# A change to a kernel

A Trainium2 kernel in raw Bass. Each change is traced through the code before it is run; then its result is given, and at the end why.

## The inputs

The reference program's inputs, by name, type and shape:

~~~text
L0_attn_a_x: float32 [2, 2048, 256]
L0_attn_a_gamma: float32 [256]
L0_attn_a_w_qkva: float32 [768, 256]
L0_attn_b_W_q: float32 [256, 1024]
L0_attn_b_W_k: float32 [256, 1024]
L0_attn_b_W_v: float32 [256, 1024]
L0_attn_b_W_o: float32 [1024, 256]
L0_ffn_W1: float32 [1024, 256]
L0_ffn_b1: float32 [1024]
L0_ffn_W2: float32 [256, 1024]
L0_ffn_b2: float32 [256]
~~~

## The kernel

This version passes the check below. Parts that the changes do not touch are left out, as marked.

~~~python
import concourse.bass as bass
from concourse import mybir
from contextlib import ExitStack
FP32 = mybir.dt.float32
FP32R = mybir.dt.float32r
ALU = mybir.AluOpType
ACT = mybir.ActivationFunctionType
START = 1
P = 128
B, T, D = 2, 2048, 256
DC = D // P
BLK = 512
CH = BLK // P
NBLK = T // BLK
TILES = T // P
FF = 1024
FC = FF // P
H, DK = 16, 64
PAIRS = H // 2
SUB = 2 * P
NSUB = T // SUB
GP = 4
UNITS = NSUB * 4
QKVA = 3 * D
LN_EPS = 1e-5
RMS_EPS = 1e-12
def hybrid_kernel(nc, x_d, gamma_d, wqkva_d, wq_d, wk_d, wv_d, wo_d, w1_d, b1_d, w2_d, b2_d, out_d):
# ... lines 28 to 31 left out
    with outer:
        def sbuf(stack, name, shape, dtype=FP32):
            return stack.enter_context(nc.sbuf_tensor(name, shape, dtype))
        def semaphores(stack):
            used = []
            @stack.callback
            def _():
                with nc.Block() as block:
                    @block.gpsimd
                    def _(pool):
                        nums = sorted(s.num for s in used)
                        starts = [n for n in nums if n - 1 not in nums]
                        ends = [n + 1 for n in nums if n + 1 not in nums]
                        for first, end in zip(starts, ends):
                            pool.sem_clear(range(first, end))
                for s in used:
                    nc.release_semaphore(s)
            def sem(name):
                used.append(nc.alloc_semaphore(name))
                return used[-1]
# ... lines 52 to 55 left out
        ident = sbuf(outer, "ident", [P, P])
        wv_hi = sbuf(outer, "wv_hi", [P, DC, H * DK], FP32R)
        wv_lo = sbuf(outer, "wv_lo", [P, DC, H * DK], FP32R)
# ... lines 59 to 73 left out
        bank = [outer.enter_context(nc.psum_tensor(f"bank{i}", [P, BLK], FP32)) for i in range(8)]
        w1t_dram = nc.dram_tensor("w1t_scratch", (P, DC * FF), FP32, kind="Internal").ap()
        w2t_dram = nc.dram_tensor("w2t_scratch", (P, FC * D), FP32, kind="Internal").ap()
        wqk_dram = [nc.dram_tensor(f"wqk_{part}_scratch", (P, PAIRS, 2, DC * P), FP32, kind="Internal").ap()
                    for part in ("hi", "lo")]
        def start_counts(eng, *semaphores_of_eng):
            for s in semaphores_of_eng:
                for one in (s if isinstance(s, list) else [s]):
                    eng.sem_inc(one, START)
        def rows(b, i, c=0, n=1):
            return xres[:, bass.ds((i * CH + (b * TILES + c)) * D, n * D)]
        class LayerNorm:
# ... lines 86 to 97 left out
            def dve_statistics(self, dve, b, i, n):
                for c in range(CH):
                    nc.vector.bn_stats(ln_stats[:, b, c, :], rows(b, i, c)).then_inc(self.stats_done[b], 1)
                dve.wait_ge(self.stats_done[b], START + (n + 1) * CH)
                nc.vector.memset(ln_filler[:, :], 0.0)
                for c in range(CH):
                    nc.vector.bn_aggr(ln_moments[:, b, c, :], ln_stats[:, b, c, :]).then_inc(self.moments_done[b], 1)
            def pool_rstd(self, pool, b, n):
                pool.wait_ge(self.moments_done[b], START + (n + 1) * CH)
# ... lines 107 to 154 left out
        with ExitStack() as st:
# ... lines 156 to 188 left out
            XB, KV, AB, QB, YB = (0, 1), (2, 3), 4, 5, (6, 7)
            WAB, SUMB = (2, 3, 4), 6
            WT = 2 * DC * FF // BLK
# ... lines 192 to 296 left out
                def project(b, i, h):
                    if h == 0:
                        pe.wait_ge(ln.low_done[b], START + (i + 1) * DC)
                    other = 1 - b
                    for what, dst, part, ready in (("kv", KV[h], 1, kv_ready), ("a", AB, 2, a_ready), ("q", QB, 0, q_ready)):
                        if what == "kv":
                            pe.wait_ge(scan_done[other], START + (i + b) * DC - (DC - 1 - h if b else 0))
                        elif h:
                            pe.wait_ge((gate_done if what == "a" else y_done)[b], START + i * DC + 1)
                        else:
                            pe.wait_ge((gate_done if what == "a" else y_done)[other], START + (i + b) * DC)
                        for k in range(DC):
                            cols = slice(part * D + h * P, part * D + (h + 1) * P)
                            last = pe_split_product(bank[dst][:, :], wa_hi[:, k, cols], wa_lo[:, k, cols],
                                                    ln.xhi[:, b, k, :], ln.xlo[:, b, k, :], k, DC - 1)
                        last.then_inc(ready[b], 1)
# ... lines 313 to 482 left out
        def feed_forward(tag, stage, w1t, w2t, final):
            with ExitStack() as st:
# ... lines 485 to 496 left out
                XB, HB, OB = (0, 1), (2, 3), ((4, 5), (6, 7))
                LAG = 2
# ... lines 499 to 557 left out
                def _(pool):
                    start_counts(pool, b2_added)
                    def iteration(i, first, last):
                        for b in range(B):
                            if not (last and final):
                                ln.pool_rstd(pool, b, n0 + i + 1)
                            pool.wait_ge(ln.normalised[b], START + (n0 + i + 1) * CH)
                            nc.gpsimd.tensor_tensor(rows(b, i, 0, CH).rearrange("p (n d) -> p n d", d=D),
                                                    rows(b, i, 0, CH).rearrange("p (n d) -> p n d", d=D),
                                                    b2_sb[:, None, :].to_broadcast([P, CH, D]),
                                                    ALU.add).then_inc(b2_added[b], 1)
                            if first and not final:
                                for m in range(4):
                                    pool.wait_ge(raw_high, b * 4 + m + 1)
                                    nc.gpsimd.tensor_tensor(split_view(ring_lo, m), raw_view(m),
                                                            split_view(ring_hi, m).bitcast(FP32),
                                                            ALU.subtract).then_inc(raw_low, 1)
                    steps(iteration, lambda: None)(pool)
# ... lines 576 to 629 left out
                    def high(b, i, f):
                        act.wait_ge(gelu_done, START + i * (2 * FC) + b * FC + f + 1)
                        nc.scalar.copy(hid_hi[:, b, f, :], hidden[:, f % 4, :]).then_inc(hhigh_done, 1)
# ... lines 633 to 700 left out
        with ExitStack() as st:
            sem, sems = semaphores(st)
            causal = sbuf(st, "causal", [P, P])
            qt = sbuf(st, "qt", [P, PAIRS, B, 2, P])
            kt = sbuf(st, "kt", [P, PAIRS, B, 2, P])
            v_all = sbuf(st, "v_all", [P, 2, B, H * DK])
            krow = sbuf(st, "krow", [P, 2, 2, 4, P])
            urow = sbuf(st, "urow", [P, 2, 4, P])
            sc_a = sbuf(st, "sc_a", [P, 4, 4, P])
            sc_b = ln.xn[:, :, :, :].rearrange("p b c d -> p (b c d)").rearrange("p (k m t) -> p k m t", k=4, m=4)
            ut = sbuf(st, "ut", [P, 2, 4, P])
            o_sum = sbuf(st, "o_sum", [P, 2, 2, BLK])
            ot_hi = sbuf(st, "ot_hi", [P, 2, 4, P], FP32R)
            ot_lo = sbuf(st, "ot_lo", [P, 2, 4, P], FP32R)
            state = sbuf(st, "state", [P, 2, 2, 4, P])
# ... lines 716 to 719 left out
            u_ready, ut_done, os_done = sem("C_u"), sem("C_ut"), sem("C_os")
            d_ready, d_added = sem("C_d"), sem("C_da")
            o_ready, o_added, o_high, o_low = sem("C_o"), sem("C_oa"), sem("C_oh"), sem("C_ol")
            urow_ready, urow_done = sem("C_urp"), sem("C_urow")
            krow_ready, krow_done = sem("C_krp"), sem("C_krow")
            out_ready, x_added = sem("C_out"), sem("C_xadd")
            SB, CB = (0, 1, 2, 3), (4, 5, 6, 7)
            QKB = (SB[0], CB[0], SB[1], CB[1], CB[2], SB[2], CB[3], SB[3])
            VB = (SB[0], CB[0], SB[1], CB[1])
            XB = ((SB[0], CB[0]), (SB[1], CB[1]))
            n0 = 2 * NBLK
            LAST_STATE = UNITS - 2
            block = st.enter_context(nc.Block())
            def unit_of(j):
                return j // 4, j // 2 % 2, j % 2
            def norm_after(j):
                return j // 8 + 1 if j % 8 == 5 else None
            def qk_set(j):
                if j % 4 == 0:
                    return j // 2 + 1 if j < UNITS else None
                return (j + 1) // 2 if j % 4 == 3 and j + 1 < UNITS else None
            def v_set(j):
                if j % 4 == 1:
                    return j // 4 * 2 + 1
                return j // 4 * 2 + 2 if j % 4 == 2 and j + 2 < UNITS else None
            def half(h):
                return slice(h * DK, (h + 1) * DK)
            @block.sync
            def _(sp):
                for s in range(1, 2 * NSUB):
                    for pp in range(GP):
                        sp.wait_ge(qk_ready, 8 * (s - 1) + 2 * pp + 2)
                        p, cols = s % 2 * GP + pp, slice(pp * BLK, (pp + 1) * BLK)
                        for part, ring in ((0, ring_hi), (1, ring_lo)):
                            sp.dma_start(ring[:, cols].bitcast(FP32),
                                         wqk_dram[part][:, p, :, :].rearrange("p x c -> p (x c)"))\
                                .then_inc(slot_loaded[pp], 16)
                sp.wait_ge(v_ready, 4 * 2 * NSUB)
                sp.dma_start(wv_hi[:, :, :].rearrange("p a b -> p (a b)").bitcast(FP32), w1t_dram).then_inc(tern_loaded, 16)
                sp.dma_start(wv_lo[:, :, :].rearrange("p a b -> p (a b)").bitcast(FP32), w2t_dram).then_inc(tern_loaded, 16)
                for pp in range(GP):
                    sp.wait_ge(slot_loaded[pp], 32 * (2 * NSUB - 1))
                sp.wait_ge(tern_loaded, 32)
            @block.gpsimd
            def _(pool):
                nc.gpsimd.memset(state[:, :, :, :, :], 0.0).then_inc(state_zero, 1)
                nc.gpsimd.memset(causal[:, :], 1.0).then_inc(mask_zero, 1)
                pool.wait_ge(mask_zero, 1)
                nc.gpsimd.affine_select(out=causal[:, :], in_=causal[:, :], compare_op=ALU.is_ge, fill=0.0,
                                        base=0, pattern=[[1, P]], channel_multiplier=-1).then_inc(masks_done, 1)
                for j in range(UNITS + 1):
                    if j:
                        for g in range(2):
                            pool.wait_ge(o_high, 2 * (j - 1) + g + 1)
                            nc.gpsimd.tensor_tensor(ot_lo[:, g, :, :].rearrange("p m t -> p (m t)"), o_sum[:, (j - 1) % 2, g, :],
                                                    ot_hi[:, g, :, :].rearrange("p m t -> p (m t)").bitcast(FP32),
                                                    ALU.subtract).then_inc(o_low, 1)
                    if norm_after(j + 1):
                        for b in range(B):
                            ln.pool_rstd(pool, b, n0 + norm_after(j + 1))
            @block.tensor
            def _(pe):
                def project(s, banks_free):
                    n, hf = s // 2, s % 2
                    pe.wait_ge(ln.low_done[1], START + (n0 + n // 2 + 1) * DC)
                    for pp in range(GP):
                        if s:
                            pe.wait_ge(slot_loaded[pp], 32 * s)
                        for x, part in ((0, 1), (1, 0)):
                            banks_free(2 * pp + x)
                            dst = bank[QKB[2 * pp + x]][:, :].rearrange("p (b t) -> p b t", b=B)
                            for k in range(DC):
                                at = ((pp * 2 + part) * DC + k) * P
                                tok = slice(n % 2 * SUB, (n % 2 + 1) * SUB)
                                last = pe_split_product(dst, ring_hi[:, at:at + P], ring_lo[:, at:at + P],
                                                        ln.xhi[:, :, k, tok], ln.xlo[:, :, k, tok], k, DC - 1)
                            last.then_inc(qk_ready, 1)
                def values(s, banks, banks_free):
                    n, c = s // 2, s % 2
                    for b in range(B):
                        pe.wait_ge(ln.low_done[b], START + (n0 + n // 2 + 1) * DC)
                    for m in range(4):
                        b, part = m // 2, m % 2
                        banks_free(m)
                        tok = slice((n % 2 * 2 + c) * P, (n % 2 * 2 + c + 1) * P)
                        cols = slice(part * BLK, (part + 1) * BLK)
                        dst = bank[banks[m]][:, :]
                        for k in range(DC):
                            x_hi, x_lo = ln.xhi[:, b, k, tok], ln.xlo[:, b, k, tok]
                            nc.tensor.matmul(dst, x_hi, wv_hi[:, k, cols], start=(k == 0), stop=False)
                            nc.tensor.matmul(dst, x_hi, wv_lo[:, k, cols], start=False, stop=False)
                            last = nc.tensor.matmul(dst, x_lo, wv_hi[:, k, cols], start=False, stop=(k == DC - 1))
                        last.then_inc(v_ready, 1)
                def scores_of(j, keys, banks_free, ready):
                    n, c, hf = unit_of(j)
                    for g in range(2):
                        for m in range(4):
                            p, b = hf * GP + g * 2 + m // 2, m % 2
                            for h in range(2):
                                if m == 0:
                                    banks_free(2 * g + h)
                                last = nc.tensor.matmul(bank[SB[2 * g + h]][:, m * P:(m + 1) * P], keys(g, m, h),
                                                        qt[half(h), p, b, c, :], start=True, stop=True)
                                if m == 3:
                                    last.then_inc(ready, 1)
                def by_state(j):
                    n, c, hf = unit_of(j)
# ... lines 827 to 832 left out
                def u_by_scores(j):
                    for g in range(2):
                        pe.wait_ge(a_masked, 4 * j + 2 * g + 2)
                        for m in range(4):
                            for h in range(2):
                                last = nc.tensor.matmul(bank[CB[2 * g + h]][half(h), m * P:(m + 1) * P], krow[:, j % 2, g, m, half(h)],
                                                        sc_a[:, 2 * g + h, m, :], start=False, stop=True, skip_group_check=True)
                                if m == 3:
                                    last.then_inc(u_ready, 1)
                def state_change(j):
                    n, c, hf = unit_of(j)
                    for g in range(2):
                        pe.wait_ge(b_masked, 4 * j + g + 1)
                        pe.wait_ge(urow_done, 2 * j + g + 1)
                        for m in range(4):
                            p, b = hf * GP + g * 2 + m // 2, m % 2
                            for h in range(2):
                                k, u = krow[:, j % 2, g, m, half(h)], urow[:, g, m, half(h)]
                                v = v_all[:, c, b, p * P + h * DK:p * P + (h + 1) * DK]
                                dst = bank[SB[g]]
                                nc.tensor.matmul(dst[half(h), m * P + h * DK:m * P + (h + 1) * DK], k, k,
                                                 start=(m == 0), stop=True, skip_group_check=True)
                            for h in range(2):
                                k, u = krow[:, j % 2, g, m, half(h)], urow[:, g, m, half(h)]
                                v = v_all[:, c, b, p * P + h * DK:p * P + (h + 1) * DK]
                                last = nc.tensor.matmul(dst[half(h), m * P + (1 - h) * DK:m * P + (2 - h) * DK], u, v,
                                                        start=False, stop=True, skip_group_check=True)
                        last.then_inc(d_ready, 1)
                def o_by_scores(j):
                    n, c, hf = unit_of(j)
                    pe.wait_ge(v_done, 4 * (2 * n + c + 1))
                    pe.wait_ge(b_masked, 4 * (j + 1))
                    for g in range(2):
# ... lines 866 to 869 left out
                                                        v_all[:, c, b, p * P + h * DK:p * P + (h + 1) * DK],
                                                        sc_b[:, 2 * g + h, m, :], start=(m == 0), stop=True, skip_group_check=True)
                        last.then_inc(o_ready, 1)
                def transposes(src, banks, ready):
                    for g in range(2):
                        for m in range(4):
                            last = nc.tensor.transpose(bank[banks[g]][:, m * P:(m + 1) * P], src(g, m), ident[:, :])
                        last.then_inc(ready, 1)
                def out_product(j, to):
                    n, c, hf = unit_of(j)
                    for b in range(B):
                        for g in range(2):
                            pe.wait_ge(o_low, 2 * j + g + 1)
                            for e in range(2):
                                p, m = hf * GP + g * 2 + e, 2 * e + b
                                dst = bank[to][:, b * D:(b + 1) * D]
                                w = [x[:, p * D:(p + 1) * D] for x in (wo_hi, wo_lo)]
                                first, done = g == 0 and e == 0, g == 1 and e == 1
                                nc.tensor.matmul(dst, ot_hi[:, g, m, :], w[0], start=first, stop=False)
                                nc.tensor.matmul(dst, ot_hi[:, g, m, :], w[1], start=False, stop=False)
                                last = nc.tensor.matmul(dst, ot_lo[:, g, m, :], w[0], start=False, stop=done)
                    last.then_inc(out_ready, 1)
                def k_rows(j, banks):
                    n, c, hf = unit_of(j)
                    transposes(lambda g, m: kt[:, hf * GP + g * 2 + m // 2, m % 2, c, :], banks, krow_ready)
                def between(j):
                    if j >= 1:
                        def s_free(x):
                            if x < 2 and j - 1 < LAST_STATE:
                                pe.wait_ge(d_added, 2 * (j - 1) + x + 1)
                            elif x >= 2:
                                pe.wait_ge(o_added, 2 * (j - 1) + x - 1)
                    else:
                        def s_free(x):
                            pass
                    def free(bank_of):
                        if bank_of in CB:
                            if j < UNITS:
                                pe.wait_ge(os_done, 4 * j + CB.index(bank_of) + 1)
                        else:
                            s_free(SB.index(bank_of))
                    if qk_set(j) is not None:
                        s = qk_set(j)
                        project(s, lambda x: free(QKB[x]))
                        if j < LAST_STATE:
                            pe.wait_ge(ut_done, 4 * (j + 1))
                            pe.wait_ge(qk_done, 8 * s + 2)
                            transposes(lambda g, m: ut[:, g, m, :], (SB[0], CB[0]), urow_ready)
                        pe.wait_ge(qk_done, 8 * s + 3)
                        if j:
                            out_product(j - 1, SB[1])
                        pe.wait_ge(qk_done, 8 * (s + 1))
                        k_rows(j + 1, (CB[2], CB[3]))
                    else:
                        if v_set(j) is not None:
                            values(v_set(j), VB, lambda x: free(VB[x]))
                        if norm_after(j):
                            pe.wait_ge(v_done, 4 * (v_set(j) + 1) - 2)
                            ln.pe_transpose(pe, 0, n0 + norm_after(j), XB[0])
                            pe.wait_ge(v_done, 4 * (v_set(j) + 1))
                            ln.pe_transpose(pe, 1, n0 + norm_after(j), XB[1])
                        for x in (*SB[2:], *CB):
                            free(x)
                        if j < LAST_STATE:
                            pe.wait_ge(ut_done, 4 * (j + 1))
                            transposes(lambda g, m: ut[:, g, m, :], (SB[2], SB[3]), urow_ready)
                        if j:
                            out_product(j - 1, CB[2])
                        if v_set(j) is not None:
                            pe.wait_ge(v_done, 4 * (v_set(j) + 1))
                        if norm_after(j):
                            for b in range(B):
                                pe.wait_ge(ln.low_done[b], START + (n0 + norm_after(j) + 1) * DC)
                        if j + 1 < UNITS:
                            k_rows(j + 1, (CB[1], CB[3]))
                pe.wait_ge(state_zero, 1)
                values(0, (SB[3], CB[3], SB[2], CB[2]), lambda x: None)
                project(0, lambda x: pe.wait_ge(v_done, {4: 4, 5: 3, 6: 2, 7: 1}.get(x, 0)) if x >= 4 else None)
                pe.wait_ge(qk_done, 8)
                k_rows(0, (CB[2], CB[3]))
                for j in range(UNITS + 1):
                    if j < UNITS:
                        n, c, hf = unit_of(j)
                        pe.wait_ge(qk_done, 8 * (2 * n + hf + 1))
                        if j:
                            if j - 1 < LAST_STATE:
                                pe.wait_ge(urow_done, 2 * j)
                            if j > 1:
                                pe.wait_ge(x_added, j - 1)
                        scores_of(j, lambda g, m, h: kt[half(h), hf * GP + g * 2 + m // 2, m % 2, c, :], lambda x: None, a_ready)
                        pe.wait_ge(krow_done, 2 * (j + 1))
                        if j > 1:
                            pe.wait_ge(d_added, 2 * (j - 1))
                        by_state(j)
                    if j:
                        pe.wait_ge(ut_done, 4 * j)
                        scores_of(j - 1, lambda g, m, h: ut[half(h), g, m, :],
                                  lambda x: pe.wait_ge(a_masked, 4 * j + x + 1) if j < UNITS else None, b_ready)
                    if j < UNITS:
                        u_by_scores(j)
                    if j:
                        if j - 1 < LAST_STATE:
                            state_change(j - 1)
# ... lines 973 to 975 left out
            def _(act):
                def store_qk(s, x):
                    act.wait_ge(qk_ready, 8 * s + x + 1)
                    to = (kt, qt)[x % 2]
                    nc.scalar.copy(to[:, s % 2 * GP + x // 2, :, :, :].rearrange("p b c t -> p (b c t)"),
                                   bank[QKB[x]][:, :]).then_inc(qk_done, 1)
                def store_v(s, banks, m):
                    act.wait_ge(v_ready, 4 * s + m + 1)
                    nc.scalar.copy(v_all[:, s % 2, m // 2, m % 2 * BLK:(m % 2 + 1) * BLK], bank[banks[m]][:, :])\
                        .then_inc(v_done, 1)
                def high(j, g):
                    act.wait_ge(o_added, 2 * j + g + 1)
                    nc.scalar.copy(ot_hi[:, g, :, :].rearrange("p m t -> p (m t)"), o_sum[:, j % 2, g, :]).then_inc(o_high, 1)
                def store_rows(to, banks, ready, done, count):
                    for g in range(2):
                        act.wait_ge(ready, count + g + 1)
                        nc.scalar.copy(to(g), bank[banks[g]][:, :]).then_inc(done, 1)
                def store_k_rows(j, banks):
                    store_rows(lambda g: krow[:, j % 2, g, :, :].rearrange("p m t -> p (m t)"), banks, krow_ready, krow_done, 2 * j)
                for m in range(4):
                    store_v(0, (SB[3], CB[3], SB[2], CB[2]), m)
                for x in range(8):
                    store_qk(0, x)
                store_k_rows(0, (CB[2], CB[3]))
                for j in range(UNITS + 1):
                    if j < UNITS:
                        for x in range(4):
                            g, h = x // 2, x % 2
                            act.wait_ge(u_ready, 4 * j + x + 1)
                            nc.scalar.copy(ut[half(h), g, :, :].rearrange("p m t -> p (m t)"), bank[CB[x]][half(h), :])\
                                .then_inc(ut_done, 1)
                        for x in range(4):
                            g, h = x // 2, x % 2
                            nc.scalar.copy(o_sum[half(1 - h), j % 2, g, :], bank[CB[x]][half(1 - h), :]).then_inc(os_done, 1)
                    if qk_set(j) is not None:
                        for x in range(8):
                            store_qk(qk_set(j), x)
                            if j and x < 2:
                                high(j - 1, x)
                        if j < LAST_STATE:
                            store_rows(lambda g: urow[:, g, :, :].rearrange("p m t -> p (m t)"), (SB[0], CB[0]),
                                       urow_ready, urow_done, 2 * j)
                        store_k_rows(j + 1, (CB[2], CB[3]))
                    else:
                        for m in range(4):
                            if v_set(j) is not None:
                                store_v(v_set(j), VB, m)
                            if m < 2:
                                high(j - 1, m)
                        if norm_after(j):
                            for b in range(B):
                                ln.act_high(act, b, n0 + norm_after(j), XB[b])
                        if j < LAST_STATE:
                            store_rows(lambda g: urow[:, g, :, :].rearrange("p m t -> p (m t)"), (SB[2], SB[3]),
                                       urow_ready, urow_done, 2 * j)
                        if j + 1 < UNITS:
                            store_k_rows(j + 1, (CB[1], CB[3]))
            @block.vector
            def _(dve):
                def mask_scores(j, to, ready, masked):
                    for x in range(4):
                        dve.wait_ge(ready, 4 * j + x + 1)
                        nc.vector.tensor_tensor(to[:, x, :, :], bank[SB[x]][:, :].rearrange("p (m t) -> p m t", m=4),
                                                causal[:, None, :].to_broadcast([P, 4, P]), ALU.mult).then_inc(masked, 1)
                dve.wait_ge(masks_done, 1)
                dve.wait_ge(state_zero, 1)
                for j in range(UNITS + 1):
                    if j < UNITS:
                        mask_scores(j, sc_a, a_ready, a_masked)
                    if j:
                        n, c, hf = unit_of(j - 1)
                        mask_scores(j - 1, sc_b, b_ready, b_masked)
                        for g in range(2 if j - 1 < LAST_STATE else 0):
                            dve.wait_ge(d_ready, 2 * (j - 1) + g + 1)
                            dst = state[:, hf, g, :, :].rearrange("p m t -> p (m t)")
                            nc.vector.tensor_tensor(dst, bank[SB[g]][:, :], dst, ALU.add).then_inc(d_added, 1)
                        for g in range(2):
                            dve.wait_ge(o_ready, 2 * (j - 1) + g + 1)
                            dve.wait_ge(os_done, 4 * (j - 1) + 2 * g + 2)
                            dst = o_sum[:, (j - 1) % 2, g, :]
                            nc.vector.tensor_tensor(dst, bank[SB[2 + g]][:, :], dst, ALU.add).then_inc(o_added, 1)
                    if norm_after(j):
                        for b in range(B):
                            dve.wait_ge(ln.rstd_done[b], START + n0 + norm_after(j) + 1)
                            ln.dve_normalise(dve, b, norm_after(j) % NBLK, n0 + norm_after(j), ln_rstd)
                        for b in range(B):
                            ln.dve_low(dve, b, n0 + norm_after(j), XB[b])
                    if norm_after(j + 1):
                        if norm_after(j + 1) == NBLK:
                            dve.wait_ge(x_added, 8)
                        for b in range(B):
                            ln.dve_statistics(dve, b, norm_after(j + 1) % NBLK, n0 + norm_after(j + 1))
                    if j:
# ... lines 1069 to 1072 left out
                        if j > 1:
                            dve.wait_ge(x_added, j - 1)
                        nc.vector.tensor_tensor(rows_of, bank[to][:, :].rearrange("p (b d) -> p b d", b=B), rows_of,
                                                ALU.add).then_inc(x_added, 1)
        feed_forward("D", 3, w1t_again, w2t_again, True)
_INS = ["L0_attn_a_x", "L0_attn_a_gamma", "L0_attn_a_w_qkva", "L0_attn_b_W_q", "L0_attn_b_W_k", "L0_attn_b_W_v",
        "L0_attn_b_W_o", "L0_ffn_W1", "L0_ffn_b1", "L0_ffn_W2", "L0_ffn_b2"]
_OUTS = [((B, T, D), "float32")]
def kernel(**inputs):
# ... lines 1082 to 1087 left out
    for name in _INS:
        a = _np.ascontiguousarray(inputs[name])
        arrays[f"in_{name}_dram"] = a
        args.append(nc.dram_tensor(f"in_{name}_dram", a.shape, _mybir.dt.from_np(a.dtype), kind="ExternalInput").ap())
    for i, (shape, dtype) in enumerate(_OUTS):
        dt = _mybir.dt.from_np(_np.dtype(dtype))
        args.append(nc.dram_tensor(f"out_{i}_dram", shape, dt, kind="ExternalOutput").ap())
# ... lines 1095 to 1099 left out
~~~

## The check

Each version is built for the chip and then run in the instruction-level simulator with its race detector on. The run must end, and the outputs must be finite and agree with the reference within bounds. A version can fail by a data race, a semaphore race, a deadlock, NaN or inf, wrong values, a read of memory that it has not written, or a refusal by the build. The simulator fills memory that was never written with NaN and refuses most reads of bytes that still belong to an earlier tile.

## Change 1, to the kernel above

~~~diff
--- before.py
+++ after.py
@@ -76,6 +76,7 @@
         w2t_dram = nc.dram_tensor("w2t_scratch", (P, FC * D), FP32, kind="Internal").ap()
         wqk_dram = [nc.dram_tensor(f"wqk_{part}_scratch", (P, PAIRS, 2, DC * P), FP32, kind="Internal").ap()
                     for part in ("hi", "lo")]
+        rows_dram = {x: nc.dram_tensor(f"{x}_rows_scratch", (P, 4, 8 * 32), FP32, kind="Internal").ap() for x in ("k", "u")}
         def start_counts(eng, *semaphores_of_eng):
             for s in semaphores_of_eng:
                 for one in (s if isinstance(s, list) else [s]):
@@ -706,9 +707,12 @@
             v_all = sbuf(st, "v_all", [P, 2, B, H * DK])
             krow = sbuf(st, "krow", [P, 2, 2, 4, P])
             urow = sbuf(st, "urow", [P, 2, 4, P])
+            k32 = sbuf(st, "k32", [P, 4, 2, 4, 32])
             sc_a = sbuf(st, "sc_a", [P, 4, 4, P])
             sc_b = ln.xn[:, :, :, :].rearrange("p b c d -> p (b c d)").rearrange("p (k m t) -> p k m t", k=4, m=4)
             ut = sbuf(st, "ut", [P, 2, 4, P])
+            turned = sc_a[:, 0:2, :, :].rearrange("p a m t -> p (a m t)").rearrange("p (t g m d) -> p t g m d", t=4, g=2, m=4)
+            landed = sc_a[:, 2:4, :, :].rearrange("p a m t -> p (a m t)").rearrange("p (r g m d) -> p r g m d", r=4, g=2, m=4)
             o_sum = sbuf(st, "o_sum", [P, 2, 2, BLK])
             ot_hi = sbuf(st, "ot_hi", [P, 2, 4, P], FP32R)
             ot_lo = sbuf(st, "ot_lo", [P, 2, 4, P], FP32R)
@@ -720,8 +724,8 @@
             u_ready, ut_done, os_done = sem("C_u"), sem("C_ut"), sem("C_os")
             d_ready, d_added = sem("C_d"), sem("C_da")
             o_ready, o_added, o_high, o_low = sem("C_o"), sem("C_oa"), sem("C_oh"), sem("C_ol")
-            urow_ready, urow_done = sem("C_urp"), sem("C_urow")
-            krow_ready, krow_done = sem("C_krp"), sem("C_krow")
+            u_turned, u_saved, u_landed, urow_done = sem("C_uturned"), sem("C_usaved"), sem("C_uland"), sem("C_urow")
+            k_turned, k_saved, k_landed, krow_done = sem("C_kturned"), sem("C_ksaved"), sem("C_kland"), sem("C_krow")
             out_ready, x_added = sem("C_out"), sem("C_xadd")
             SB, CB = (0, 1, 2, 3), (4, 5, 6, 7)
             QKB = (SB[0], CB[0], SB[1], CB[1], CB[2], SB[2], CB[3], SB[3])
@@ -744,22 +748,51 @@
                 return j // 4 * 2 + 2 if j % 4 == 2 and j + 2 < UNITS else None
             def half(h):
                 return slice(h * DK, (h + 1) * DK)
+            def ring_of(ring, x, pp, pairs=1):
+                return ring[:, :].rearrange("p (n x c) -> p n x c", n=GP, x=2)[:, pp:pp + pairs, x, :]
             @block.sync
             def _(sp):
-                for s in range(1, 2 * NSUB):
-                    for pp in range(GP):
-                        sp.wait_ge(qk_ready, 8 * (s - 1) + 2 * pp + 2)
-                        p, cols = s % 2 * GP + pp, slice(pp * BLK, (pp + 1) * BLK)
+                def move(scratch, turned_tile, landed_tile, saved, landing, count):
+                    sp.dma_start(scratch, turned_tile.rearrange("p t g m d -> p t (g m d)")).then_inc(saved, 16)
+                    sp.wait_ge(saved, 16 * (count + 1))
+                    for t in range(4):
+                        sp.dma_start(landed_tile[t * 32:(t + 1) * 32, :, :, :, :].rearrange("p r g m d -> p r (g m d)"),
+                                     scratch.rearrange("(r p) t c -> t p r c", r=4)[t]).then_inc(landing, 16)
+                def move_k(j):
+                    sp.wait_ge(k_turned, 2 * (j + 1))
+                    move(rows_dram["k"], k32[:, :, :, :, :], k32[:, :, :, :, :], k_saved, k_landed, j)
+                def move_u(j):
+                    sp.wait_ge(u_turned, 2 * (j + 1))
+                    move(rows_dram["u"], turned, landed, u_saved, u_landed, j)
+                def load_weights(s, x):
+                    for pp in range(0, GP, 2):
+                        sp.wait_ge(qk_ready, 8 * (s - 1) + GP * (1 - x) + pp + 2)
+                        pair = slice(s % 2 * GP + pp, s % 2 * GP + pp + 2)
                         for part, ring in ((0, ring_hi), (1, ring_lo)):
-                            sp.dma_start(ring[:, cols].bitcast(FP32),
-                                         wqk_dram[part][:, p, :, :].rearrange("p x c -> p (x c)"))\
-                                .then_inc(slot_loaded[pp], 16)
-                sp.wait_ge(v_ready, 4 * 2 * NSUB)
-                sp.dma_start(wv_hi[:, :, :].rearrange("p a b -> p (a b)").bitcast(FP32), w1t_dram).then_inc(tern_loaded, 16)
-                sp.dma_start(wv_lo[:, :, :].rearrange("p a b -> p (a b)").bitcast(FP32), w2t_dram).then_inc(tern_loaded, 16)
-                for pp in range(GP):
-                    sp.wait_ge(slot_loaded[pp], 32 * (2 * NSUB - 1))
+                            sp.dma_start(ring_of(ring, x, pp, 2).bitcast(FP32), wqk_dram[part][:, pair, x, :])\
+                                .then_inc(slot_loaded[(1 - x) * 2 + pp // 2], 16)
+                move_k(0)
+                for x in (1, 0):
+                    load_weights(1, x)
+                for j in range(UNITS):
+                    if j < LAST_STATE:
+                        move_u(j)
+                    s = qk_set(j)
+                    if s is not None and s + 1 < 2 * NSUB:
+                        load_weights(s + 1, 1)
+                    if j + 1 < UNITS:
+                        move_k(j + 1)
+                    if s is not None and s + 1 < 2 * NSUB:
+                        load_weights(s + 1, 0)
+                    if j == UNITS - 3:
+                        sp.wait_ge(v_ready, 4 * 2 * NSUB)
+                        sp.dma_start(wv_hi[:, :, :].rearrange("p a b -> p (a b)").bitcast(FP32), w1t_dram).then_inc(tern_loaded, 16)
+                        sp.dma_start(wv_lo[:, :, :].rearrange("p a b -> p (a b)").bitcast(FP32), w2t_dram).then_inc(tern_loaded, 16)
+                for x in range(GP):
+                    sp.wait_ge(slot_loaded[x], 32 * (2 * NSUB - 1))
                 sp.wait_ge(tern_loaded, 32)
+                sp.wait_ge(k_landed, 64 * UNITS)
+                sp.wait_ge(u_landed, 64 * LAST_STATE)
             @block.gpsimd
             def _(pool):
                 nc.gpsimd.memset(state[:, :, :, :, :], 0.0).then_inc(state_zero, 1)
@@ -779,21 +812,23 @@
                             ln.pool_rstd(pool, b, n0 + norm_after(j + 1))
             @block.tensor
             def _(pe):
-                def project(s, banks_free):
+                def project(s, banks_free, after_keys=None):
                     n, hf = s // 2, s % 2
                     pe.wait_ge(ln.low_done[1], START + (n0 + n // 2 + 1) * DC)
-                    for pp in range(GP):
-                        if s:
-                            pe.wait_ge(slot_loaded[pp], 32 * s)
-                        for x, part in ((0, 1), (1, 0)):
-                            banks_free(2 * pp + x)
-                            dst = bank[QKB[2 * pp + x]][:, :].rearrange("p (b t) -> p b t", b=B)
+                    for x, part in ((0, 1), (1, 0)):
+                        for pp in range(GP):
+                            if s and pp % 2 == 0:
+                                pe.wait_ge(slot_loaded[x * 2 + pp // 2], 32 * s)
+                            banks_free(GP * x + pp)
+                            dst = bank[QKB[GP * x + pp]][:, :].rearrange("p (b t) -> p b t", b=B)
                             for k in range(DC):
                                 at = ((pp * 2 + part) * DC + k) * P
                                 tok = slice(n % 2 * SUB, (n % 2 + 1) * SUB)
                                 last = pe_split_product(dst, ring_hi[:, at:at + P], ring_lo[:, at:at + P],
                                                         ln.xhi[:, :, k, tok], ln.xlo[:, :, k, tok], k, DC - 1)
                             last.then_inc(qk_ready, 1)
+                        if x == 0 and after_keys:
+                            after_keys()
                 def values(s, banks, banks_free):
                     n, c = s // 2, s % 2
                     for b in range(B):
@@ -835,25 +870,25 @@
                         pe.wait_ge(a_masked, 4 * j + 2 * g + 2)
                         for m in range(4):
                             for h in range(2):
-                                last = nc.tensor.matmul(bank[CB[2 * g + h]][half(h), m * P:(m + 1) * P], krow[:, j % 2, g, m, half(h)],
+                                last = nc.tensor.matmul(bank[CB[2 * g + h]][half(h), m * P:(m + 1) * P],
+                                                        krow[:, j % 2, g, m, half(h)],
                                                         sc_a[:, 2 * g + h, m, :], start=False, stop=True, skip_group_check=True)
                                 if m == 3:
                                     last.then_inc(u_ready, 1)
                 def state_change(j):
                     n, c, hf = unit_of(j)
+                    pe.wait_ge(urow_done, 2 * (j + 1))
                     for g in range(2):
                         pe.wait_ge(b_masked, 4 * j + g + 1)
-                        pe.wait_ge(urow_done, 2 * j + g + 1)
                         for m in range(4):
                             p, b = hf * GP + g * 2 + m // 2, m % 2
                             for h in range(2):
-                                k, u = krow[:, j % 2, g, m, half(h)], urow[:, g, m, half(h)]
-                                v = v_all[:, c, b, p * P + h * DK:p * P + (h + 1) * DK]
+                                k = krow[:, j % 2, g, m, half(h)]
                                 dst = bank[SB[g]]
                                 nc.tensor.matmul(dst[half(h), m * P + h * DK:m * P + (h + 1) * DK], k, k,
                                                  start=(m == 0), stop=True, skip_group_check=True)
                             for h in range(2):
-                                k, u = krow[:, j % 2, g, m, half(h)], urow[:, g, m, half(h)]
+                                u = urow[:, g, m, half(h)]
                                 v = v_all[:, c, b, p * P + h * DK:p * P + (h + 1) * DK]
                                 last = nc.tensor.matmul(dst[half(h), m * P + (1 - h) * DK:m * P + (2 - h) * DK], u, v,
                                                         start=False, stop=True, skip_group_check=True)
@@ -870,11 +905,6 @@
                                                         v_all[:, c, b, p * P + h * DK:p * P + (h + 1) * DK],
                                                         sc_b[:, 2 * g + h, m, :], start=(m == 0), stop=True, skip_group_check=True)
                         last.then_inc(o_ready, 1)
-                def transposes(src, banks, ready):
-                    for g in range(2):
-                        for m in range(4):
-                            last = nc.tensor.transpose(bank[banks[g]][:, m * P:(m + 1) * P], src(g, m), ident[:, :])
-                        last.then_inc(ready, 1)
                 def out_product(j, to):
                     n, c, hf = unit_of(j)
                     for b in range(B):
@@ -889,9 +919,6 @@
                                 nc.tensor.matmul(dst, ot_hi[:, g, m, :], w[1], start=False, stop=False)
                                 last = nc.tensor.matmul(dst, ot_lo[:, g, m, :], w[0], start=False, stop=done)
                     last.then_inc(out_ready, 1)
-                def k_rows(j, banks):
-                    n, c, hf = unit_of(j)
-                    transposes(lambda g, m: kt[:, hf * GP + g * 2 + m // 2, m % 2, c, :], banks, krow_ready)
                 def between(j):
                     if j >= 1:
                         def s_free(x):
@@ -910,16 +937,10 @@
                             s_free(SB.index(bank_of))
                     if qk_set(j) is not None:
                         s = qk_set(j)
-                        project(s, lambda x: free(QKB[x]))
-                        if j < LAST_STATE:
-                            pe.wait_ge(ut_done, 4 * (j + 1))
-                            pe.wait_ge(qk_done, 8 * s + 2)
-                            transposes(lambda g, m: ut[:, g, m, :], (SB[0], CB[0]), urow_ready)
-                        pe.wait_ge(qk_done, 8 * s + 3)
-                        if j:
+                        def out_of_former():
+                            pe.wait_ge(qk_done, 8 * s + 3)
                             out_product(j - 1, SB[1])
-                        pe.wait_ge(qk_done, 8 * (s + 1))
-                        k_rows(j + 1, (CB[2], CB[3]))
+                        project(s, lambda x: free(QKB[x]), out_of_former if j else None)
                     else:
                         if v_set(j) is not None:
                             values(v_set(j), VB, lambda x: free(VB[x]))
@@ -930,9 +951,6 @@
                             ln.pe_transpose(pe, 1, n0 + norm_after(j), XB[1])
                         for x in (*SB[2:], *CB):
                             free(x)
-                        if j < LAST_STATE:
-                            pe.wait_ge(ut_done, 4 * (j + 1))
-                            transposes(lambda g, m: ut[:, g, m, :], (SB[2], SB[3]), urow_ready)
                         if j:
                             out_product(j - 1, CB[2])
                         if v_set(j) is not None:
@@ -940,24 +958,20 @@
                         if norm_after(j):
                             for b in range(B):
                                 pe.wait_ge(ln.low_done[b], START + (n0 + norm_after(j) + 1) * DC)
-                        if j + 1 < UNITS:
-                            k_rows(j + 1, (CB[1], CB[3]))
                 pe.wait_ge(state_zero, 1)
-                values(0, (SB[3], CB[3], SB[2], CB[2]), lambda x: None)
-                project(0, lambda x: pe.wait_ge(v_done, {4: 4, 5: 3, 6: 2, 7: 1}.get(x, 0)) if x >= 4 else None)
-                pe.wait_ge(qk_done, 8)
-                k_rows(0, (CB[2], CB[3]))
+                project(0, lambda x: None)
+                values(0, VB, lambda m: pe.wait_ge(qk_done, m + 1))
                 for j in range(UNITS + 1):
                     if j < UNITS:
                         n, c, hf = unit_of(j)
-                        pe.wait_ge(qk_done, 8 * (2 * n + hf + 1))
-                        if j:
-                            if j - 1 < LAST_STATE:
-                                pe.wait_ge(urow_done, 2 * j)
-                            if j > 1:
-                                pe.wait_ge(x_added, j - 1)
-                        scores_of(j, lambda g, m, h: kt[half(h), hf * GP + g * 2 + m // 2, m % 2, c, :], lambda x: None, a_ready)
-                        pe.wait_ge(krow_done, 2 * (j + 1))
+                        if j > 1:
+                            pe.wait_ge(x_added, j - 1)
+                        if j == 0:
+                            pe.wait_ge(v_done, 4)
+                        def pairs_ready(x):
+                            if x % 2 == 0:
+                                pe.wait_ge(qk_done, 8 * (2 * n + hf) + 6 + x)
+                        scores_of(j, lambda g, m, h: kt[half(h), hf * GP + g * 2 + m // 2, m % 2, c, :], pairs_ready, a_ready)
                         if j > 1:
                             pe.wait_ge(d_added, 2 * (j - 1))
                         by_state(j)
@@ -966,6 +980,7 @@
                         scores_of(j - 1, lambda g, m, h: ut[half(h), g, m, :],
                                   lambda x: pe.wait_ge(a_masked, 4 * j + x + 1) if j < UNITS else None, b_ready)
                     if j < UNITS:
+                        pe.wait_ge(krow_done, 2 * (j + 1))
                         u_by_scores(j)
                     if j:
                         if j - 1 < LAST_STATE:
@@ -976,8 +991,8 @@
             def _(act):
                 def store_qk(s, x):
                     act.wait_ge(qk_ready, 8 * s + x + 1)
-                    to = (kt, qt)[x % 2]
-                    nc.scalar.copy(to[:, s % 2 * GP + x // 2, :, :, :].rearrange("p b c t -> p (b c t)"),
+                    to = (kt, qt)[x // GP]
+                    nc.scalar.copy(to[:, s % 2 * GP + x % GP, :, :, :].rearrange("p b c t -> p (b c t)"),
                                    bank[QKB[x]][:, :]).then_inc(qk_done, 1)
                 def store_v(s, banks, m):
                     act.wait_ge(v_ready, 4 * s + m + 1)
@@ -986,22 +1001,31 @@
                 def high(j, g):
                     act.wait_ge(o_added, 2 * j + g + 1)
                     nc.scalar.copy(ot_hi[:, g, :, :].rearrange("p m t -> p (m t)"), o_sum[:, j % 2, g, :]).then_inc(o_high, 1)
-                def store_rows(to, banks, ready, done, count):
+                def store_rows(landed_tile, rows_tile, landing, count, done):
+                    act.wait_ge(landing, 64 * (count + 1))
                     for g in range(2):
-                        act.wait_ge(ready, count + g + 1)
-                        nc.scalar.copy(to(g), bank[banks[g]][:, :]).then_inc(done, 1)
-                def store_k_rows(j, banks):
-                    store_rows(lambda g: krow[:, j % 2, g, :, :].rearrange("p m t -> p (m t)"), banks, krow_ready, krow_done, 2 * j)
-                for m in range(4):
-                    store_v(0, (SB[3], CB[3], SB[2], CB[2]), m)
+                        nc.scalar.copy(rows_tile[:, g, :, :].rearrange("p m (r d) -> p m r d", r=4),
+                                       landed_tile[:, :, g, :, :].rearrange("p r m d -> p m r d")).then_inc(done, 1)
+                def store_u_rows(j):
+                    if j:
+                        act.wait_ge(d_ready, 2 * j)
+                    store_rows(landed, urow, u_landed, j, urow_done)
+                def store_k_rows(j):
+                    if j > 1:
+                        act.wait_ge(d_ready, 2 * (j - 1))
+                    store_rows(k32[:, :, :, :, :], krow[:, j % 2, :, :, :], k_landed, j, krow_done)
                 for x in range(8):
                     store_qk(0, x)
-                store_k_rows(0, (CB[2], CB[3]))
+                for m in range(4):
+                    store_v(0, VB, m)
+                store_k_rows(0)
                 for j in range(UNITS + 1):
                     if j < UNITS:
                         for x in range(4):
                             g, h = x // 2, x % 2
                             act.wait_ge(u_ready, 4 * j + x + 1)
+                            if x == 0 and 0 < j <= LAST_STATE:
+                                act.wait_ge(u_turned, 2 * j)
                             nc.scalar.copy(ut[half(h), g, :, :].rearrange("p m t -> p (m t)"), bank[CB[x]][half(h), :])\
                                 .then_inc(ut_done, 1)
                         for x in range(4):
@@ -1012,10 +1036,8 @@
                             store_qk(qk_set(j), x)
                             if j and x < 2:
                                 high(j - 1, x)
-                        if j < LAST_STATE:
-                            store_rows(lambda g: urow[:, g, :, :].rearrange("p m t -> p (m t)"), (SB[0], CB[0]),
-                                       urow_ready, urow_done, 2 * j)
-                        store_k_rows(j + 1, (CB[2], CB[3]))
+                            if x == 5 and j < LAST_STATE:
+                                store_u_rows(j)
                     else:
                         for m in range(4):
                             if v_set(j) is not None:
@@ -1026,19 +1048,36 @@
                             for b in range(B):
                                 ln.act_high(act, b, n0 + norm_after(j), XB[b])
                         if j < LAST_STATE:
-                            store_rows(lambda g: urow[:, g, :, :].rearrange("p m t -> p (m t)"), (SB[2], SB[3]),
-                                       urow_ready, urow_done, 2 * j)
-                        if j + 1 < UNITS:
-                            store_k_rows(j + 1, (CB[1], CB[3]))
+                            store_u_rows(j)
+                    if j + 1 < UNITS:
+                        store_k_rows(j + 1)
             @block.vector
             def _(dve):
                 def mask_scores(j, to, ready, masked):
                     for x in range(4):
                         dve.wait_ge(ready, 4 * j + x + 1)
+                        if x == 0 and to is sc_a and 0 < j <= LAST_STATE:
+                            dve.wait_ge(urow_done, 2 * j)
                         nc.vector.tensor_tensor(to[:, x, :, :], bank[SB[x]][:, :].rearrange("p (m t) -> p m t", m=4),
                                                 causal[:, None, :].to_broadcast([P, 4, P]), ALU.mult).then_inc(masked, 1)
+                def turn_keys(j):
+                    n, c, hf = unit_of(j)
+                    if j:
+                        dve.wait_ge(krow_done, 2 * j)
+                    for g in range(2):
+                        dve.wait_ge(qk_done, 8 * (2 * n + hf) + 2 * g + 2)
+                        first = hf * GP + g * 2
+                        nc.vector.transpose(k32[:, :, g, :, :],
+                                            kt[:, first:first + 2, :, c, :].rearrange("p n b (t i) -> p t (n b) i", i=32))\
+                            .then_inc(k_turned, 1)
+                def turn_u(j):
+                    dve.wait_ge(ut_done, 4 * (j + 1))
+                    for g in range(2):
+                        nc.vector.transpose(turned[:, :, g, :, :], ut[:, g, :, :].rearrange("p m (t i) -> p t m i", i=32))\
+                            .then_inc(u_turned, 1)
                 dve.wait_ge(masks_done, 1)
                 dve.wait_ge(state_zero, 1)
+                turn_keys(0)
                 for j in range(UNITS + 1):
                     if j < UNITS:
                         mask_scores(j, sc_a, a_ready, a_masked)
@@ -1049,11 +1088,16 @@
                             dve.wait_ge(d_ready, 2 * (j - 1) + g + 1)
                             dst = state[:, hf, g, :, :].rearrange("p m t -> p (m t)")
                             nc.vector.tensor_tensor(dst, bank[SB[g]][:, :], dst, ALU.add).then_inc(d_added, 1)
+                    if j < LAST_STATE:
+                        turn_u(j)
+                    if j:
                         for g in range(2):
                             dve.wait_ge(o_ready, 2 * (j - 1) + g + 1)
                             dve.wait_ge(os_done, 4 * (j - 1) + 2 * g + 2)
                             dst = o_sum[:, (j - 1) % 2, g, :]
                             nc.vector.tensor_tensor(dst, bank[SB[2 + g]][:, :], dst, ALU.add).then_inc(o_added, 1)
+                    if j + 1 < UNITS:
+                        turn_keys(j + 1)
                     if norm_after(j):
                         for b in range(B):
                             dve.wait_ge(ln.rstd_done[b], START + n0 + norm_after(j) + 1)
~~~

### Trace

1. The diff in order.
 - DRAM scratch `rows_dram` for "k" and "u", shape (128, 4, 256).
 - New tile `k32` (4*2*4*32*4 = 4096 B per partition); `turned` and `landed` alias `sc_a[:, 0:2]` and `sc_a[:, 2:4]`.
 - `krow_ready`/`urow_ready` go; `*_turned`, `*_saved`, `*_landed` come.
 - The sync program is rewritten: `move_k`, `move_u`, `load_weights`.
 - `project` does four keys, then four queries; `after_keys` is new.
 - `state_change` waits for both `urow_done` counts first; PE transposes, `k_rows` and their waits go.
 - Start order becomes `project(0)`, then `values(0, VB)`.
 - `scores_of` gets `pairs_ready`; the `krow_done` wait moves to before `u_by_scores`.
 - ScalarE: `store_qk` index, `store_rows`, waits on `d_ready` and `u_turned`.
 - VectorE: `turn_keys`, `turn_u`, and a `urow_done` wait before `sc_a`.

2. Space. The printed stage C tiles are causal 512, qt and kt 32768, v_all 16384, krow 8192, urow 4096, sc_a 8192, ut 4096, o_sum 8192, ot 8192, state 8192: 98816 B, and 102912 B with `k32`. The outer tiles are partly unprinted (ln, ring, wo and others), so no total can be formed. About 208 KiB per partition is usable by the Trainium skill's SBUF page. This stays a residual risk.

3. Is the transposed layout right? VectorE transposes 32x32 blocks only, as the Trainium skill says on its VectorE page. For `turn_u`, `turned[32q+i, t, g, m, d] = ut[32q+d, g, m, 32t+i]`. The save copies it to scratch. Then `landed_tile[t*32...]` takes `scratch.rearrange("(r p) t c -> t p r c", r=4)[t]`, so `landed[32t+i, r, g, m, d] = scratch[32r+i, t, gmd]`. The copy with `p m (r d)` gives row token 32t+i, dim 32r+d, which equals ut[32r+d, g, m, 32t+i]. For keys, `(n b)` merges strides 512 and 256 with b=2, and m = 2n+b matches `m // 2, m % 2`. Values are right, and every element of the tile is written before it is read.

4. DMA shapes. The SBUF side keeps partitions in dim 0 (32 or 128), and later dims stay inside the row. `ring_of` splits 2048 columns as 4*2*256, matching `at = ((pp*2+part)*DC+k)*P`. The source `wqk_dram[part][:, pair, x, :]` is (128, 2, 256). All agree.

5. Slot semaphores. The load for x=1 (part 1, keys) increments `slot_loaded[0 + pp//2]`; `project` at x=0, part=1 waits on `slot_loaded[0*2 + pp//2]` for 32*s. Queries use indices 2 and 3. Before overwriting, the wait for s=1, x=1, pp=0 is qk_ready 2 (keys 0 and 1 done); x=0, pp=2 is 8. For s=15 they are 114 and 120. The final wait, 32*15, matches. Only two DMAs share each count and the full 32 is awaited, so partial completions cannot satisfy it.

6. Are `k_landed` and the scratch reused too early? Four DMAs give 64 and ScalarE waits for 64*(j+1). The next save needs k_turned 2*(j+2); `turn_keys(j+1)` waits for `krow_done, 2*(j+1)`, which follows `k_landed`. This also protects `k32`. Within one move, `sp.wait_ge(saved, 16 * (count + 1))` separates the save from the landing into the same tile. No overlap remains.

7. Does `turn_u(j)` overwrite `sc_a` while `u_by_scores(j)` reads it? It waits for `ut_done` 4*(j+1); each ut copy waits for u_ready 4*j+x+1, up to all four. All reads of `sc_a` are therefore complete. The next writer, `mask_scores(j+1)`, waits for `urow_done, 2*j` in its own index. At j=30 that is 60, covering unit 29; at j=31 there was no `turn_u(30)`. ScalarE's rewrite of `ut` waits for u_turned 2*j, and the score matmuls on the old `ut` precede the new u_ready on TensorE, whose matmuls the skill says complete in program order.

8. Row tile reuse. `store_k_rows(j)` writes krow[j%2] after d_ready 2*(j-1), so state_change(j-2) is over; for j=31 that is 60, exactly the total produced by units 0 to 29. `store_u_rows(j)` waits for 2*j, covering state_change(j-1). Both producers lie earlier in the TensorE program.

9. Banks at the start. `project(0)` fills all eight after the former stage's block. `values(0, VB)` waits for qk_done m+1, and VB[m] is QKB[m]. Unit 0 then waits for v_done 4; qk_done 6 before SB0/SB1, and 8 before SB2/SB3 (QKB[5], QKB[7]). `by_state` comes after qk_done 8, freeing CB2/CB3. `project` waits only for `low_done[1]`, but that first normalisation belongs to the former stage: this stage's first `dve_low` is at j=5, and `between(5)` waits for both batches.

10. Banks between units. After `between(3)`, set 2: SB1 is stored as x=2, `out_of_former` waits for qk_done 8s+3 before writing SB1, and unit 4 waits for x_added 3 before scoring. Query banks are protected by `pairs_ready` at 8*2+6 and 8*2+8. After an ordinary `between`, v_done and x_added cover VB and CB2. At j=30 there are no values, so SB0/SB1 lack a direct wait before scores of unit 31. `out_product(29)` waits for o_low 60, reached through o_high and o_added, which VectorE performs after d_added; that closes it.

11. kt reuse. Set 2 overwrites slot 0 in ScalarE iteration 3. `turn_keys(2)` read it in VectorE iteration 1, and ScalarE waited for its landing in `store_k_rows(2)` at iteration 1. Set 3 at iteration 4 likewise follows `store_k_rows(3)` at iteration 2.

12. Deadlock, trip j=3 with s=2. SP runs move_u(3), keys of set 3, move_k(4), queries of set 3. VectorE does turn_u(3), which needs u_ready(3), which needs krow_done 8 from ScalarE iteration 2. Then o_added(2) permits `high(2, x)` after stores x=0,1. Stores x=2,3 need only keys, so turn_keys(4) at qk_done 18 and 20 proceeds. `out_product(2)` gets o_low, then queries follow. At x=5 ScalarE waits for u_landed 256; SP's move_u(3) comes before its weight waits. d_ready 6 is from state_change(2), before `between(3)`. No cycle.
 Trip 0 runs equally: move_k(0), set 1 loads, move_u(0). At j=29, `sp.wait_ge(v_ready, 64)` follows move_k(30), and set 15 values come in between(29), which needs no later move. At the end k_landed 64*32 and u_landed 64*30 match.

13. Unseen lines: `by_state`, `o_by_scores`, `pe_split_product` and the LayerNorm bodies are not changed in what they need here.

14. No fault follows from the printed lines. The riskiest new access is the transposed write into aliased `sc_a`; `dve.wait_ge(ut_done, 4 * (j + 1))` before it and the `urow_done` wait after it close that. The remaining doubt is space for `k32` and builder rules on the multi-dimensional transpose. The forecast is a pass.

Verdict before the run: it passes the check (chance of passing: 79 in 100).

### Result

The version passed the check. It also gave the right result on a Trainium2 chip.

## Why change 1 passed

A near version failed with a data race:

~~~text
PsumBankConflict: PSUM bank conflict (core 0): Activation READ(bank0) and the earlier PE WRITE(bank0) both use PSUM bank 0, partitions 0-31, and nothing orders them: the earlier instruction is PE instruction #1382 and engine Activation is only synchronized with PE instructions through #1363.
Prior Instruction I-4023 :  PE Matmult wait:S[C_qkd]>=6 out=[dt.float32@bank0_set:[[512, 128], [1, 128]]] in=[dt.float32@qt_set:[[4096, 64], [1, 128]], dt.float32@kt_set:[[4096, 64], [1, 128]]] start_tensor_calc=True stop_tensor_calc=True tile_size=(64, 128) tile_position=(0, 0) 
[cut]
~~~

From that version to this one:

~~~diff
--- before.py
+++ after.py
@@ -967,4 +967,6 @@
                         if j > 1:
                             pe.wait_ge(x_added, j - 1)
+                        if j == 0:
+                            pe.wait_ge(v_done, 4)
                         def pairs_ready(x):
                             if x % 2 == 0:
~~~

The easiest place to break is the start. The version changed here ran `values(0, (SB[3], CB[3], SB[2], CB[2]), ...)` first; `project(0)` then waited on `v_done` before reusing those four banks, and unit 0 waited for all eight `qk_done`. Now `project(0)` comes first and `values(0, VB, ...)` writes SB[0], CB[0], SB[1], CB[1]. ScalarE empties them in `store_v(0, VB, m)` after its eight `store_qk`, so no `qk_done` count covers those reads. `pairs_ready` asks for only `qk_done` 6, then 8.

`if j == 0: pe.wait_ge(v_done, 4)` closes this: all four copies have finished before `scores_of(0)` writes SB[0]. In later units `between` has its own `v_done` wait where it runs `values`.

The near version differs only in lacking these two lines. Its message names a PE matmul on `kt` and `qt` that waited `C_qkd` >= 6 and wrote bank 0, against an Activation read of bank 0. The reading instruction is cut off; likely it is `store_v(0, VB, 0)`. The deciding rule is the message's: both use one bank and nothing orders them. The Trainium skill's PSUM page likewise has two engines collide on one bank and quadrant. The near version on a chip: not run.

The trace in hindsight. The forecast was right. Step 9 decided it: "Unit 0 then waits for v_done 4" is the line whose absence failed the near version, though the step does not spell out that the scores would overwrite `SB[0]` before `store_v` reads it. Step 14 ranked the `sc_a` alias as riskiest. Recounted and right: 98816 B, `qk_ready` 114 and 120 for set 15, `u_landed` 256 at j=3, `d_ready` 60 at j=31. The pass settles step 2's doubt on space and the doubt on the builder's acceptance of the multi-dimensional transposes. Step 9's words on the former stage's block and normalisation, and step 12's placing of `state_change(2)` before `between(3)`, rest partly on left-out lines.

To carry over. When a prologue is reordered so that a different product fills the PSUM banks last, check that the first later writer of each bank waits on the semaphore of that product's evacuation, or on a count reached only after that evacuation, not only on the one of the product it used to follow.
